# A change to a kernel

A Trainium2 kernel in raw Bass. Each change is traced through the code before it is run; then its result is given, and at the end why.

## The inputs

From the reference program:

~~~python
kernel_name = 'mk_prb_d4_jaxref_r8_6595e9'
~~~

The reference program's inputs, by name, type and shape:

~~~text
L0_attn_z: float32 [8, 256, 128]
L0_attn_wq: float32 [128, 64]
L0_attn_wk: float32 [128, 64]
L0_attn_wv: float32 [128, 64]
L0_attn_fcq_w: float32 [64, 1024]
L0_attn_fcq_b: float32 [1024]
L0_attn_fck_w: float32 [64, 1024]
L0_attn_fck_b: float32 [1024]
L0_attn_fcv_w: float32 [64, 1024]
L0_attn_fcv_b: float32 [1024]
L0_attn_fco_w: float32 [1024, 128]
L0_attn_fco_b: float32 [128]
L0_ffn_ln_g: float32 [128]
L0_ffn_ln_b: float32 [128]
L0_ffn_w_qkv_l: float32 [128, 1536]
L0_ffn_w_out_l: float32 [512, 128]
L0_ffn_null_q: float32 [128]
L0_ffn_rt_q: float32 [1, 128]
L0_ffn_rt_kv: float32 [1, 128]
L0_ffn_rms_g: float32 [128]
L0_ffn_w_q_h: float32 [128, 512]
L0_ffn_w_kv_h: float32 [128, 8, 128]
L0_ffn_null_kv: float32 [2, 8, 64]
L0_ffn_w_out_h: float32 [512, 128]
L1_attn_Wq: float32 [256, 128]
L1_attn_Wk: float32 [256, 128]
L1_attn_Wv: float32 [1024, 128]
L1_attn_Wk_enc: float32 [256, 128]
L1_attn_Wv_enc: float32 [1024, 128]
L1_attn_Wout: float32 [128, 1024]
L1_ffn_w_router: float32 [8, 128]
L1_ffn_w1: float32 [8, 128, 176]
L1_ffn_w2: float32 [8, 176, 128]
L1_ffn_w3: float32 [8, 128, 176]
L2_attn_w_qkv: float32 [384, 128]
L2_attn_w_proj: float32 [128, 128]
L2_attn_b_proj: float32 [128]
L2_ffn_Wr: float32 [128, 8]
L2_ffn_W1: float32 [8, 128, 512]
L2_ffn_W2: float32 [8, 512, 128]
L3_attn_W_in: float32 [512, 128]
L3_attn_conv_w: float32 [256, 1, 4]
L3_attn_conv_b: float32 [256]
L3_attn_W_x: float32 [33, 256]
L3_attn_A_log: float32 [256, 16]
L3_attn_D_param: float32 [256]
L3_attn_W_dt: float32 [256, 1]
L3_attn_b_dt: float32 [256]
L3_attn_W_out: float32 [128, 256]
L3_ffn_qweights: int32 [6, 128, 128]
L3_ffn_scales: float32 [6, 128, 8]
L3_ffn_biases: float32 [6, 128]
L3_ffn_lora_a: float32 [6, 32, 128]
L3_ffn_lora_b: float32 [6, 128, 32]
L3_ffn_ln_gamma: float32 [3, 128]
L3_ffn_ln_beta: float32 [3, 128]
~~~

## The kernel

This version passes the check below. Parts that the changes do not touch are left out, as marked.

~~~python
from contextlib import ExitStack, contextmanager
import numpy as np
import concourse.bass as bass
from concourse import mybir
F32 = mybir.dt.float32
I32 = mybir.dt.int32
BF16 = mybir.dt.bfloat16
ALU = mybir.AluOpType
ACT = mybir.ActivationFunctionType
AXX = mybir.AxisListType.X
BATCH, SEQ, DIM = 8, 256, 128
P = 128
TOKENS = BATCH * SEQ
TILES = TOKENS // P
SUB = SEQ // P
CHUNK = 512
CHUNKS = TOKENS // CHUNK
CT = CHUNK // P
LN_EPS = 1e-5
HEADS = 16
HD = 64
PAIRS = HEADS // 2
# ... lines 23 to 28 left out
L1_ENC = 64
L1_EPS = 1e-12
# ... lines 31 to 33 left out
QUADS = 4
# ... lines 35 to 38 left out
SLOT_WIDTH = P + 2
SLOT_CHUNK, CHUNK_RING = 4, 3
# ... lines 41 to 44 left out
PART_ROWS = 32
# ... lines 46 to 50 left out
def signals(nc, *names):
    held = ExitStack()
    turn = 1 - RETIRED[0][0] if RETIRED else 0
    sems = {n: held.enter_context(nc.semaphore(f"{n}_{turn}")) for n in names}
    yield Names(**sems)
    for _, earlier in RETIRED:
        earlier.close()
    RETIRED[:] = [(turn, held)]
    for s in sems.values():
        nc.sync.sem_clear(s)
class Steps:
    def __init__(self, engine, sem):
        self.engine, self.sem, self.n = engine, sem, 0
# ... lines 64 to 290 left out
    before, early, late = [], [[] for _ in range(SEQS * PAIRS + 4)], [[] for _ in range(SEQS * PAIRS + 4)]
# ... lines 292 to 295 left out
        values = [("values", q, i) for i in range(2 * SUB if ffn else 1)] + [("null_scores", q, 0)] * ffn
        for i, job in enumerate(values):
# ... lines 298 to 301 left out
def pair_attention_stage(nc, k, b, c, fills=()):
# ... lines 303 to 305 left out
    YB, TA, OB, JB = 3, 4, 6, 7
    before, early, late = pair_jobs(ffn)
    steps = range(U + 4)
    order = before + [job for u in steps for job in early[u] + late[u]]
    number = {job: i for i, job in enumerate(order)}
    inputs = 2 if ffn else 1
    jb = k.psum[JB]
    def by_act(job):
        what, _, i = job
# ... lines 315 to 332 left out
        def wait_saved(engine, job):
            engine.wait_ge(s.act_saved_job if by_act(job) else s.dve_saved_job, saved_count(job))
        def wait_made(engine, job):
            engine.wait_ge(s.job_made, number[job] + 1)
# ... lines 337 to 409 left out
                def weigh_values(u):
                    q, p = u // PAIRS, u % PAIRS
                    pe.wait_ge(s.turned_saved, 2 * (u + 1))
                    if p == 0:
                        for i in range(2 * SUB - 2, 2 * SUB) if ffn else range(1):
                            wait_saved(pe, ("values", q, i))
                    if u >= 1:
                        pe.wait_ge(s.out_saved, u)
                    for kt in range(SUB):
                        for j in range(2):
                            last = nc.tensor.matmul(k.psum[OB][HD * j:HD * (j + 1), 0:SEQ], c.value(q, 2 * p + j, kt),
                                                    k.probsT[:, 2 * (u % PAIR_TBUF) + j, kt, :], start=(kt == 0), stop=(kt == SUB - 1))
                    last.then_inc(s.values_weighed, 1)
# ... lines 423 to 570 left out
                def normalise(u):
                    dve.wait_ge(s.probs_ready, 2 * SUB * (u + 1))
                    if nulled(u):
                        n = nulled_count(u)
                        dve.wait_ge(s.null_exps, n)
                        nc.vector.tensor_tensor(k.pair_sum[:, u % 2, :], k.pair_sum[:, u % 2, :], k.null_exp[:, u % 2, :], ALU.add).then_inc(s.sums_ready, 1)
                        dve.wait_ge(s.sums_ready, n)
                    nc.vector.reciprocal(k.pair_recip[:, u % 2, :], k.pair_sum[:, u % 2, :]).then_inc(s.recip_ready, 1)
                    dve.wait_ge(s.recip_ready, u + 1)
                    for j in range(2):
                        for t in range(SUB):
                            piece = k.probs[:, 2 * (u % PAIR_BUF) + j, t, :]
                            i = SUB * j + t
                            nc.vector.tensor_scalar(piece, piece, k.pair_recip[:, u % 2, i:i + 1], None, ALU.mult).then_inc(s.probs_normed, 1)
                    if nulled(u):
                        if u % PAIRS == PAIRS // 2 and u >= PAIRS:
                            wait_made(dve, ("null_probs", u // PAIRS - 1, 0))
                        h = 2 * (u % PAIRS) - PAIRS
                        nc.vector.tensor_tensor(k.null_probs[:, :, h:h + 2].rearrange("p t j -> p j t"), four(k.null_exp[:, u % 2, :]),
                                                four(k.pair_recip[:, u % 2, :]), ALU.mult).then_inc(s.null_weights, 1)
# ... lines 591 to 704 left out
    tiles = slice(TILES // 2 * half, TILES // 2 * (half + 1))
# ... lines 706 to 800 left out
    before = [("straight", 0, 0), ("swapped", 0, 0), ("straight", 0, 1), ("swapped", 0, 1)]
# ... lines 802 to 814 left out
def narrow_attention_stage(nc, k, w):
    N = QUADS * BATCH
    T_AFTER, V_AFTER = 4, 5
    SEND_FROM, PER_TURN = 11, 3
    OB, JB = 6, 7
    steps = range(N + 9)
    before, pre, early, late = narrow_jobs()
    order = before + [job for g in steps for job in pre[g] + early[g] + late[g]]
    number = {job: i for i, job in enumerate(order)}
# ... lines 824 to 832 left out
        at = 2 * CHUNK * ring(use, half)
# ... lines 834 to 836 left out
    def rows_of(j):
        return slice(PART_ROWS * j, PART_ROWS * (j + 1))
    with signals(nc, "rows_sent", "first_loaded", "weights_loaded", "gate_step", "cleared", "centred", "exped", "marked", "slots_found", "rows_copied", "job_made", "job_saved", "query_ready", "sum_ready", "keys_ready", "scores_ready", "max_taken",
                 "turned_ready", "probs_ready", "weighed", "out_saved", "recip_ready", "bias_added", "ones_set") as s:
        def wait_saved(engine, job):
            engine.wait_ge(s.job_saved, number[job] + 1)
        def wait_made(engine, job):
            engine.wait_ge(s.job_made, number[job] + 1)
        with nc.Block() as block:
# ... lines 846 to 891 left out
            def _(pe):
                def do(job):
# ... lines 894 to 921 left out
                    else:
                        if q <= BATCH:
                            for t in range(SUB):
                                at = SEQ * (q - 1) + P * t
# ... lines 926 to 931 left out
                def wait_banks(use):
                    n = use_of[use]
                    for back, half in ((1, 0), (2, 1)):
                        if n >= back:
                            kind, g = uses[n - back]
                            pe.wait_ge(s.max_taken if kind == "scores" else s.probs_ready, 2 * g + half + 1)
                def scores(g):
# ... lines 939 to 946 left out
                    last.then_inc(s.scores_ready, 1)
# ... lines 948 to 956 left out
                def weigh_values(g):
                    q, n = g // QUADS, g % QUADS
                    if n == 0:
                        wait_saved(pe, ("values_output", q + 1, 0))
                        pe.wait_ge(s.ones_set, 3)
                    pe.wait_ge(s.probs_ready, 2 * (g + 1))
                    if g >= 1:
                        pe.wait_ge(s.out_saved, g)
                    for kt in range(SUB):
                        for j in range(4):
                            h = 8 * (n // 2) + 2 * j + n % 2
                            last = nc.tensor.matmul(k.psum[OB][rows_of(j), 0:SEQ], w.padded_values[:, q % 2, kt, h, :], k.quad_probs[:, g % 2, j, kt, :],
                                                    start=(kt == 0), stop=(kt == SUB - 1))
                    last.then_inc(s.weighed, 1)
# ... lines 971 to 988 left out
            def _(act):
                def exponentials(g):
                    act.wait_ge(s.turned_ready, g + 1)
                    if g >= 2:
                        act.wait_ge(s.weighed, g - 1)
                    for half in range(2):
                        nc.scalar.activation(k.quad_probs[:, g % 2, 2 * half:2 * half + 2, :, :].rearrange("p j t n -> p (j t n)"),
                                             ring_pair(("turned", g), half), ACT.Exp).then_inc(s.probs_ready, 1)
                def save_out(g):
                    q, n = g // QUADS, g % QUADS
                    act.wait_ge(s.weighed, g + 1)
                    if q >= 2 and n == 0:
                        wait_made(act, ("out_turn", q - 2, 1))
                    nc.scalar.activation(k.outT[:, q % 2, n, :], k.psum[OB][:, 0:SEQ], ACT.Copy).then_inc(s.out_saved, 1)
                for g in steps:
# ... lines 1004 to 1009 left out
                    if g == NARROW_GATE.exp:
                        act.wait_ge(s.centred, 1)
                        nc.scalar.activation(k.gate[:, :, :], k.gate[:, :, :], ACT.Exp).then_inc(s.exped, 1)
            @block.vector
            def _(dve):
                def do(job):
# ... lines 1016 to 1018 left out
                    if what == "counts":
                        ins = nc.vector.tensor_copy(k.count_parts[:, :], jb[:, 0:2 * P])
                    elif what in ("straight", "swapped"):
# ... lines 1022 to 1026 left out
                        ins = nc.vector.tensor_tensor(dst[:, m % 2, :, :], jb[:, :].rearrange("p (i n) -> p i n", i=2), table[:, :, :], ALU.mult)
                    elif what == "max_turn":
                        dve.wait_ge(s.query_ready, 2 * (q + 1))
                        if q >= 1:
                            dve.wait_ge(s.turned_ready, QUADS * q)
                        ins = nc.vector.tensor_tensor(k.shifted_query[:, :, :], k.query[:, q % 2, :, :], jb[:, :].rearrange("p (i n) -> p i n", i=2), ALU.add)
                    elif what == "out_turn":
                        n = SUB * q + i
                        turned = jb[:, :].rearrange("p (g j c) -> p g j c", g=QUADS, c=PART_ROWS)
                        nc.vector.reciprocal(k.quad_recip[:, i, :, :], turned[:, :, :, L2_D]).then_inc(s.recip_ready, 1)
                        if q >= 1 and i == 0:
                            wait_made(dve, ("y_turn", q - 1, 0))
                        dve.wait_ge(s.recip_ready, n + 1)
                        ins = nc.vector.tensor_tensor(k.mix[:, i, :].rearrange("p (g j d) -> p g j d", g=QUADS, d=L2_D), turned[:, :, :, 0:L2_D],
                                                      k.quad_recip[:, i, :, :].unsqueeze(3).to_broadcast([P, QUADS, 4, L2_D]), ALU.mult)
                    elif what == "y_turn":
                        ins = nc.vector.tensor_copy(k.yT[:, 0, :], jb[:, 0:SEQ])
                    else:
                        if q <= BATCH:
                            if q == 1:
                                dve.wait_ge(s.ones_set, 3)
                            if q >= 3:
                                dve.wait_ge(s.weighed, QUADS * (q - 2))
                            ins = nc.vector.tensor_copy(w.padded_values[:, (q - 1) % 2, :, :, 0:L2_D],
                                                        jb[:, SEQ:2 * SEQ].rearrange("p (t h d) -> p t h d", t=SUB, d=L2_D))
                        if q >= 3:
                            dve.wait_ge(s.bias_added, 1)
                            rows = k.x[:, SUB * (q - 3):SUB * (q - 2), :]
                            ins = nc.vector.tensor_tensor(rows, rows, jb[:, 0:SEQ].rearrange("p (t n) -> p t n", t=SUB), ALU.add)
                    ins.then_inc(s.job_saved, 1)
                def maxima(g, half):
                    q, n = g // QUADS, g % QUADS
                    dve.wait_ge(s.scores_ready, g + 1)
                    if n == 0 and q >= 2:
                        wait_made(dve, ("max_turn", q - 2, 0))
                    into = k.row_max[:, q % 2, n // 2, :, :].rearrange("p t (j c) -> p j t c", c=PART_ROWS)[:, 2 * half:2 * half + 2, :, 16 + n % 2]
# ... lines 1063 to 1082 left out
def taylor_jobs():
    N = QUADS * BATCH
    slots = [[[] for _ in range(N + 4)] for _ in range(3)]
    first = [("query_keys", 0, 0), ("enc_keys", 0, 0), ("query_keys", 0, 1)]
    for q in range(BATCH):
        g = QUADS * (q - 1)
        jobs = [(0, 0, ("query_keys", q, 0)), (0, 1, ("enc_keys", q, 0)), (1, 0, ("values", q, 0)), (1, 1, ("values", q, 1)), (2, 0, ("values", q, 2)),
                (2, 1, ("values", q, 3)), (3, 0, ("enc_values", q, 0)), (3, 1, ("query_keys", q, 1))]
        for step, slot, job in jobs:
            if q >= 1:
# ... lines 1093 to 1125 stand in the diff
        def wait_made(engine, job):
            engine.wait_ge(s.job_made, number[job] + 1)
        with nc.Block() as block:
# ... lines 1129 to 1140 stand in the diff
                pool.wait_ge(s.slots_found, 1)
                pool.wait_ge(s.rows_copied, 2)
                for t in range(2 * TILES):
                    pool.wait_ge(s.scores_ready, TAYLOR_GATE.finish + t // 2)
                    send_rows(nc, k, w, s, t)
            @block.sync
            def _(sp):
                load_first_chunks(nc, k, w, sp, s)
            @block.tensor
            def _(pe):
                def do(job):
                    what, q, i = job
                    n = number[job]
# ... lines 1154 to 1156 left out
                    if n >= filling:
                        wait_saved(pe, order[n - 1])
                    tokens, encoded = k.xnT[:, SEQ * q:SEQ * (q + 1)], k.xnT[:, SEQ * q:SEQ * q + L1_ENC]
                    if what == "counts":
                        pe.wait_ge(s.marked, 2)
# ... lines 1162 to 1164 left out
                    elif what == "query_keys":
                        for j, weight in enumerate((w.w_q, w.w_k)):
                            last = nc.tensor.matmul(jb[:, SEQ * j:SEQ * (j + 1)], weight[:, P * i:P * (i + 1)], tokens, start=True, stop=True)
                    elif what == "enc_keys":
                        for j in range(2):
                            last = nc.tensor.matmul(jb[:, L1_ENC * j:L1_ENC * (j + 1)], w.w_k_enc[:, P * j:P * (j + 1)], encoded, start=True, stop=True)
                    elif what == "values":
                        t, half = i // 2, i % 2
                        last = nc.tensor.matmul(jb[:, :], tokens[:, P * t:P * (t + 1)], w.w_v[:, CHUNK * half:CHUNK * (half + 1)], start=True, stop=True)
# ... lines 1174 to 1186 stand in the diff
                                                        start=(o == 0), stop=(o == PAIRS - 1))
                    last.then_inc(s.job_made, 1)
                def scores(g):
                    q, n = g // QUADS, g % QUADS
                    wait_saved(pe, ("query_keys", q, n // 2))
                    if n == 0:
                        wait_saved(pe, ("enc_keys", q, 0))
                    if g >= 1:
                        pe.wait_ge(s.squared, 3 * g)
                    for j in range(4):
                        query = w.query[rows_of(j), q % 2, n, :]
                        nc.tensor.matmul(k.psum[j][:, 0:SEQ], w.kT[rows_of(j), q % 2, n // 2, 0:P], query, start=True, stop=True)
                    for j in range(4):
                        query = w.query[rows_of(j), q % 2, n, :]
# ... lines 1201 to 1230 stand in the diff
                for g in steps:
                    if g < N:
                        scores(g)
# ... lines 1234 to 1244 stand in the diff
            def _(act):
                def do(job):
                    what, q, i = job
                    if not by_act(job):
                        return
                    wait_made(act, job)
                    jb = job_bank(job)
                    if what == "values":
# ... lines 1253 to 1267 stand in the diff
                    if g >= 2:
                        act.wait_ge(s.weighed, 2 * (g - 1))
# ... lines 1270 to 1292 stand in the diff
            @block.vector
            def _(dve):
                def do(job):
                    what, q, i = job
                    if by_act(job):
                        return
                    wait_made(dve, job)
                    jb = job_bank(job)
                    if what == "counts":
                        ins = nc.vector.tensor_copy(k.count_parts[:, :], jb[:, 0:2 * P])
                    elif what == "query_keys":
                        if q >= 2:
                            dve.wait_ge(s.scores_ready, QUADS * (q - 1))
                        for one in range(2):
                            nc.vector.tensor_scalar(w.query[:, q % 2, 2 * i + one, :], jb[:, 0:SEQ], k.head16[:, one:one + 1], None, ALU.mult)
                        ins = nc.vector.tensor_copy(w.kT[:, q % 2, i, :], jb[:, SEQ:2 * SEQ])
                    elif what == "enc_keys":
                        if q >= 2:
                            dve.wait_ge(s.scores_ready, QUADS * (q - 1))
                        ins = nc.vector.tensor_copy(w.k_encT[:, q % 2, :, :].rearrange("p c n -> p (c n)"), jb[:, 0:2 * L1_ENC])
                    else:
                        rows = k.x[:, SUB * q:SUB * (q + 1), :]
                        ins = nc.vector.tensor_tensor(rows, rows, jb[:, 0:SEQ].rearrange("p (t n) -> p t n", t=SUB), ALU.add)
                    ins.then_inc(s.dve_saved_job, 1)
                def finish_kernel(g):
                    for c in range(2):
                        dve.wait_ge(s.squared, 3 * g + c + 1)
                        A = w.kernel[:, g % 2, 2 * c:2 * c + 2, :]
                        nc.vector.scalar_tensor_tensor(A, A, 1.0, w.causal[:, :].unsqueeze(1).to_broadcast([P, 2, WIDE]), ALU.add, ALU.mult)\
                            .then_inc(s.kernel_ready, 1)
# ... lines 1323 to 1340 stand in the diff
                for g in steps:
# ... lines 1342 to 1354 stand in the diff
                        wait_saved(dve, ("counts", 0, 0))
                    gate_at_step(nc, k, w, dve, s, gating, g, TAYLOR_GATE, False)
def send_rows(nc, k, w, s, n):
    r, t = n // TILES, n % TILES
    nc.gpsimd.indirect_dma_start(out=w.slots, out_offset=bass.IndirectOffsetOnAxis(ap=k.slot[:, r, t:t + 1], axis=0),
                                 in_=w.rows[:, t, :], in_offset=None).then_inc(s.rows_sent, 16)
def load_first_chunks(nc, k, w, sp, s):
    for dst, name in w.expert_loads:
        nc.sync.dma_start(dst, k.dram[name]).then_inc(s.weights_loaded, 16)
    sp.wait_ge(s.weights_loaded, 16 * len(w.expert_loads))
    sp.wait_ge(s.rows_sent, 16 * 2 * TILES)
    for c in range(CHUNK_RING):
        nc.sync.dma_start(w.ring[:, c, :, :], w.slots[P * SLOT_CHUNK * c:P * SLOT_CHUNK * (c + 1), :].rearrange("(j p) n -> p j n", p=P))\
            .then_inc(s.first_loaded, 16)
    sp.wait_ge(s.first_loaded, 16 * CHUNK_RING)
def sparse_experts_stage(nc, k, w, gated):
    N, CHUNKS_ALL = SLOT_TILES, (SLOT_TILES + SLOT_CHUNK - 1) // SLOT_CHUNK
    WIDE = w.up_width
    FC = 2 if gated else L2_FC
    with signals(nc, "loaded_0", "loaded_1", "loaded_2", "padded", "row_turned", "row_saved", "up_made", "silu_ready", "hidden_ready", "hidden_turned",
# ... lines 1375 to 1382 left out
        with nc.Block() as block:
            @block.sync
            def _(sp):
                for c in range(CHUNK_RING, CHUNKS_ALL):
# ... lines 1387 to 1389 left out
                    first = P * SLOT_CHUNK * c
# ... lines 1391 to 1394 left out
                for c in range(CHUNKS):
                    for r in range(2):
                        first = TOKENS * r + CHUNK * c
# ... lines 1398 to 1440 left out
            def _(act):
                def save_row(i):
# ... lines 1443 to 1445 left out
                    nc.scalar.activation(w.row_T[:, i % 2, :], k.psum[i % 2][:, 0:P], ACT.Copy).then_inc(s.row_saved, 1)
                save_row(0)
                for i in range(N + 2):
# ... lines 1449 to 1460 left out
                    if 0 <= i - 2 < N:
# ... lines 1462 to 1465 left out
                        nc.scalar.activation(w.y_rows[:, j % 4, :], k.psum[6 + j % 2][:, 0:P], ACT.Copy).then_inc(s.y_saved, 1)
# ... lines 1467 to 1510 left out
def ssm_prepare_stage(nc, k, w):
    with signals(nc, "cleared", "x_made", "x_saved", "x_tapped", "z_made", "z_saved", "conv_made", "ssm_ready", "proj_made", "proj_saved", "dt_made",
                 "dt_biased", "dt_folded", "dt_exped", "dt_logged", "decay_exped", "dve_step", "conv_step", "lora_made", "linear_made", "linear_turned",
                 "linear_saved", "b_made", "c_stored") as s:
        def cols(g):
# ... lines 1516 to 1688 left out
def ssm_scan_stage(nc, k, w):
# ... lines 1690 to 1692 left out
    PER_Q = L3_N * L3_DC
# ... lines 1694 to 1838 left out
def quantised_ffn_stage(nc, k, w, out):
    BLOCKS = L3_LIN // 2
    UNITS = BLOCKS * CHUNKS
    with signals(nc, "first_made", "biased", "dve_step", "moments_ready", "rstd_ready", "scales_ready", "normed", "turned", "gelu_ready", "second_made",
# ... lines 1843 to 1849 left out
        with nc.Block() as block:
# ... lines 1851 to 1907 left out
            def _(act):
# ... lines 1909 to 1912 left out
                def normalise(u):
                    act.wait_ge(s.scales_ready, u // 2 + 1)
                    for j in range(CT):
                        t = CT * (u % CHUNKS) + j
                        nc.scalar.activation(w.y[:, t, :], w.y[:, t, :], ACT.Identity, scale=k.rstd[:, t:t + 1],
                                             bias=w.shift[:, t:t + 1]).then_inc(s.normed, 1)
                def gelu(u):
# ... lines 1920 to 1923 left out
                    nc.scalar.activation(w.gelu[:, u % 2, :], k.psum[4 + u % 2][:, :], ACT.Gelu, scale=w.gamma[:, blk:blk + 1],
                                         bias=w.beta[:, blk:blk + 1]).then_inc(s.gelu_ready, 1)
# ... lines 1926 to 1933 left out
            def _(dve):
# ... lines 1935 to 1946 left out
                def moments(i):
# ... lines 1948 to 1952 left out
                    if i >= 2:
                        dve.wait_ge(s.normed, 2 * CT * (i - 1))
                    step.add(nc.vector.tensor_scalar(k.rstd[:, tiles], k.moments[:, tiles, 1], LN_EPS, None, ALU.add))
                    step.wait()
                    nc.vector.reciprocal(k.rstd[:, tiles], k.rstd[:, tiles]).then_inc(s.moments_ready, 1)
                def scales(i):
                    tiles = couple_tiles(i)
                    dve.wait_ge(s.rstd_ready, i + 1)
                    if i >= 2:
                        dve.wait_ge(s.normed, 2 * CT * (i - 1))
# ... lines 1963 to 1972 left out
                def add_rows(g):
                    dve.wait_ge(s.h_turned, g + 1)
                    rows = k.x[:, chunk_tiles(g), :]
                    nc.vector.tensor_tensor(rows, rows, k.psum[g][:, :].rearrange("p (t n) -> p t n", t=CT), ALU.add).then_inc(s.x_added, 1)
# ... lines 1977 to 2015 left out
def layer3(nc, k, d, out):
    with ExitStack() as held:
        def sb(name, shape, dt=F32):
            return held.enter_context(nc.sbuf_tensor(name, shape, dt))
# ... lines 2020 to 2043 left out
        with ExitStack() as ffn:
# ... lines 2045 to 2047 left out
            w.shift = ffn.enter_context(nc.sbuf_tensor("shift", [P, TILES], F32))
            quantised_ffn_stage(nc, k, w, out)
def layer0(nc, k, d):
    with ExitStack() as held:
        def sb(name, shape):
            return held.enter_context(nc.sbuf_tensor(name, shape, F32))
        w = Names(
            cols=sb("norm_cols", [P, 3]), inT=sb("in_T", [HD, 3, P]), fc=sb("fc", [HD, 3, HEADS * HD]), fused=sb("fused", [P, 2, HEADS * HD]),
# ... lines 2056 to 2069 left out
        layer_norm_stage(nc, k, loads, first=d["x"])
        layer0_prepare_stage(nc, k, w)
        main = Names(
            kind="l0", w=w, wq=lambda p: w.fused[:, 0, P * p:P * (p + 1)], wk=lambda p: w.fused[:, 1, P * p:P * (p + 1)],
            value=lambda q, h, kt: k.values[:, q % 2, kt, 0:HD], wo=lambda o: w.wo_folded[:, o, :])
# ... lines 2075 to 2078 left out
        routed = Names(
            kind="l0ffn", w=w, wq=lambda p: of(p, 0), wk=lambda p: of(p, 1), wv=lambda half: (w.qkv_h if half else w.qkv_l)[:, 2, :],
            value=lambda q, h, kt: k.values[:, q % 2, kt, HD * h:HD * (h + 1)], wo=lambda o: (w.wo_l if o < 4 else w.wo_h)[:, o % 4, :])
        pair_attention_stage(nc, k, 0, routed, fills=(k.slots_1, k.slots_2))
def use_experts_buffers(k, w, width):
# ... lines 2084 to 2088 left out
    values = k.values[:, :, :, :].rearrange("p i t n -> p (i t n)")
    w.hid_T = values[:, 0:2 * CHUNK].rearrange("p (i n) -> p i n", i=2)
    w.y_rows = values[:, 2 * CHUNK:3 * CHUNK].rearrange("p (i n) -> p i n", i=4)
    w.picked = k.keys[:, :, :].rearrange("p h n -> p (h n)").rearrange("p (r t n) -> p r t n", r=2, t=TILES)
    w.dest = k.dest
def layer1(nc, k, d):
    with ExitStack() as held:
        def sb(name, shape):
            return held.enter_context(nc.sbuf_tensor(name, shape, F32))
        w = Names(
            w_q=sb("w_q", [P, 256]), w_k=sb("w_k", [P, 256]), w_k_enc=sb("w_k_enc", [P, 256]), w_v=sb("w_v", [P, 1024]),
            w_v_enc=sb("w_v_enc", [P, 1024]), w_out=sb("w_out", [P, PAIRS, P]), router=sb("router1", [P, L1_E]),
# ... lines 2101 to 2112 stand in the diff
            (w.w_q[:, :], "w_q1"), (w.w_k[:, :], "w_k1"), (w.w_k_enc[:, :], "w_k_enc1"), (w.w_v[:, :], "w_v1"), (w.w_v_enc[:, :], "w_v_enc1"),
            (w.w_out[:, :, :], "w_out1"), (w.causal[:, :], "causal"), (k.counting[:, :], "counting"), (k.routing[:, :], "routing"))]
        layer_norm_stage(nc, k, loads, router=(w.router[:, :], d["router1"]))
        taylor_attention_stage(nc, k, w)
        sparse_experts_stage(nc, k, w, True)
def layer2(nc, k, d):
    with ExitStack() as held:
        def sb(name, shape):
            return held.enter_context(nc.sbuf_tensor(name, shape, F32))
        w = Names(
            w_rot=sb("w_rot", [P, 8, P]), w_v=sb("w_v2", [P, P]), wo=sb("wo2", [P, P]), obias=sb("obias2", [P, P]), head_rows=sb("head_rows", [P, 4]),
            router=sb("router2", [P, L2_E]), up=sb("up2", [P, L2_E * L2_F]), up_width=L2_F, down=sb("down2", [P, L2_E * L2_F]),
            padded_values=sb("padded_values", [P, 2, SUB, HEADS, 32]), ring=sb("ring2", [P, CHUNK_RING, SLOT_CHUNK, SLOT_WIDTH]),
            slots=k.slots_2, found=k.found_2, rows=sb("rows2", [P, TILES, SLOT_WIDTH]))
# ... lines 2127 to 2132 left out
def build(nc, d, out):
    with ExitStack() as held:
        def sb(name, shape, dt=F32):
            return held.enter_context(nc.sbuf_tensor(name, shape, dt))
        k = Names(
            dram=d, slots_1=nc.dram_tensor("slots_1", (SLOTS, SLOT_WIDTH), F32, kind="Internal").ap(),
            slots_2=nc.dram_tensor("slots_2", (SLOTS, SLOT_WIDTH), F32, kind="Internal").ap(),
            found_1=nc.dram_tensor("found_1", (2 * TOKENS + SLOTS, P), F32, kind="Internal").ap(),
            found_2=nc.dram_tensor("found_2", (2 * TOKENS + SLOTS, P), F32, kind="Internal").ap(),
            c_rows=nc.dram_tensor("c_rows", (L3_N, TOKENS), F32, kind="Internal").ap(), scratch=nc.dram_tensor("scratch", (BATCH, SEQ), F32, kind="Internal").ap(),
            psum_all=held.enter_context(nc.psum_tensor("psum_all", [P, 8 * CHUNK], F32)),
# ... lines 2144 to 2158 left out
        k.psum = [k.psum_all[:, CHUNK * i:CHUNK * (i + 1)] for i in range(8)]
        k.banks = k.psum_all[:, :].rearrange("p (b n) -> p b n", n=CHUNK)
# ... lines 2161 to 2199 left out
        for _, earlier in RETIRED:
            earlier.close()
        RETIRED.clear()
def rows_first(a, n):
    return a.reshape(n, P, -1).transpose(1, 0, 2)
def lay_out(i):
# ... lines 2206 to 2225 left out
    for h in range(PAIRS):
        rows = slice(HD * (h % 2), HD * (h % 2 + 1))
# ... lines 2228 to 2235 left out
    a["logk"] = np.log(np.array([[KQ]] * BATCH + [[KKV]] * BATCH, f))
# ... lines 2237 to 2239 left out
    for j in range(2):
        for half in range(2):
            window[HD * j + half, 64 * half:64 * (half + 1)] = 1.0
            for t in range(SUB):
                window[HD * j + half, P + SEQ * t:P + SEQ * (t + 1)] = np.where(abs(2 * t + half - token // 64) <= 1, 0.0, -2.0 ** 127)
# ... lines 2245 to 2247 left out
    a["head16"] = (r[:, None] // L1_FD % 2 == np.arange(2)).astype(f)
    inv = (f(1.0) / f(10000.0) ** (np.arange(0, L2_D, 2, dtype=f) / f(L2_D))).astype(f)
    angle = (token.astype(f)[None, :] * inv[r % L2_D % 4][:, None]).astype(f)
    sign = np.where(r % L2_D < 4, -1.0, 1.0)[:, None]
    scale = np.array([L2_D ** -0.5, 1.0])[None, :, None]
    a["rot_cos"] = (np.cos(angle.astype(np.float64))[:, None, :] * scale).astype(f)
    a["rot_sin"] = ((sign * np.sin(angle.astype(np.float64)))[:, None, :] * scale).astype(f)
# ... lines 2255 to 2261 stand in the diff
    down = z((L1_E, 2 * P, P), f)
    down[:, :L1_H] = i["L1_ffn_w2"]
    a["down1"] = rows_first(down.reshape(-1, P), 2 * L1_E).reshape(P, -1)
    a["counting"] = np.concatenate([(r[None, :] >= r[:, None]).astype(f), np.ones((P, P), f)], 1)
    carry = np.ones((L1_E, TILES), f)
    carry[:, 0] = 0.0
    row_of = [np.arange(L1_E), np.ones(L1_E), P * np.arange(TILES), carry.reshape(-1), np.arange(SLOT_TILES)]
# ... lines 2269 to 2275 left out
    a["causal"] = np.concatenate([tri, np.ones((P, P), f), tri], 1)
    w = i["L2_attn_w_qkv"].reshape(3, HEADS, L2_D, P)
    straight, swapped = [0, 2, 4, 6, 1, 3, 5, 7], [1, 3, 5, 7, 0, 2, 4, 6]
    w_rot = z((P, 2, 2, 2, 4, PART_ROWS), f)
    for turn, half, n, j, one in np.ndindex(2, 2, 2, 4, 2):
        w_rot[:, turn, half, n, j, L2_D * one:L2_D * (one + 1)] = w[n, 8 * half + 2 * j + one][swapped if turn else straight].T
    a["w_rot"] = w_rot.reshape(P, 8, P)
    row = r % PART_ROWS
# ... lines 2284 to 2309 left out
def kernel(**inputs):
# ... lines 2311 to 2320 left out
~~~

## The check

Each version is built for the chip and then run in the instruction-level simulator with its race detector on. The run must end, and the outputs must be finite and agree with the reference within bounds. A version can fail by a data race, a semaphore race, a deadlock, NaN or inf, wrong values, a read of memory that it has not written, or a refusal by the build. The simulator fills memory that was never written with NaN and refuses most reads of bytes that still belong to an earlier tile.

## Change 1, to the kernel above

~~~diff
--- before.py
+++ after.py
@@ -1093,33 +1093,31 @@
                 slots[slot][g + step].append(job)
             elif job not in first:
                 slots[0][0].append(job)
-        for n in range(QUADS):
-            slots[2][QUADS * q + n + 2].append(("y_turn", q, n))
-        slots[0][QUADS * q + 6].insert(0, ("output", q, 0))
+        slots[0][QUADS * q + (8 if q + 1 < BATCH else 5)].insert(0, ("output", q, 0))
     slots[2][TAYLOR_GATE.count].append(("counts", 0, 0))
     return first, slots
 def taylor_attention_stage(nc, k, w):
     N = QUADS * BATCH
     steps = range(N + 4)
     WIDE = SEQ + P
-    EB, OB, JB = 4, 6, 7
-    ob = k.psum[OB]
-    V1 = HD + 1
+    EB, AB, DB, JB = 4, 5, 6, 7
+    HALF = HD // 2
+    enc_scores = k.psum[EB].rearrange("p (c n) -> p c n", c=2)
     before, slots = taylor_jobs()
     order = before + [job for g in steps for slot in slots for job in slot[g]]
     number = {job: i for i, job in enumerate(order)}
     filling = len(before) + len(slots[0][0])
     def job_bank(job):
-        return k.psum[OB if number[job] < filling and (filling - number[job]) % 2 == 0 else JB]
+        return k.psum[DB if number[job] < filling and (filling - number[job]) % 2 == 0 else JB]
     def by_act(job):
-        return job[0] in ("values", "enc_values", "y_turn")
+        return job[0] in ("values", "enc_values")
     def saved_count(job):
         return sum(by_act(j) == by_act(job) for j in order[:number[job] + 1])
     def rows_of(j):
         return slice(PART_ROWS * j, PART_ROWS * (j + 1))
     def kernel_of(g, j):
         return w.kernel[:, g % 2, j, :]
-    with signals(nc, "rows_sent", "first_loaded", "weights_loaded", "gate_step", "cleared", "centred", "exped", "marked", "slots_found", "rows_copied", "job_made", "act_saved_job", "dve_saved_job", "scores_ready", "squared", "kernel_ready", "weighed", "product_saved", "norm_ready", "recip_ready",
+    with signals(nc, "rows_sent", "first_loaded", "weights_loaded", "gate_step", "cleared", "centred", "exped", "marked", "slots_found", "rows_copied", "job_made", "act_saved_job", "dve_saved_job", "scores_ready", "squared", "kernel_ready", "weighed", "norm_ready", "recip_ready",
                  "normed", "background") as s:
         def wait_saved(engine, job):
             engine.wait_ge(s.act_saved_job if by_act(job) else s.dve_saved_job, saved_count(job))
@@ -1129,12 +1127,12 @@
             @block.gpsimd
             def _(pool):
                 low, high = slice(0, L1_ENC), slice(L1_ENC, P)
-                nc.gpsimd.memset(w.values1[:, :, :, :, HD:V1], 1.0).then_inc(s.background, 1)
-                for n, (rows, cols, value) in enumerate(((low, slice(HD, V1), 1.0), (high, slice(V1 + HD, 2 * V1), 1.0), (low, slice(V1, 2 * V1), 0.0),
-                                                         (high, slice(0, V1), 0.0))):
-                    pool.wait_ge(s.background, n + 1)
-                    nc.gpsimd.memset(w.v_enc[rows, :, :, cols], value).then_inc(s.background, 1)
-                pool.wait_ge(s.background, 5)
+                for n, (part, value) in enumerate(((w.ones[:, 0, :], 1.0), (w.ones[low, 1, :], 1.0), (w.ones[high, 1, :], 0.0), (w.ones[low, 2, :], 0.0),
+                                                   (w.ones[high, 2, :], 1.0), (w.v_enc[low, :, :, 1, :], 0.0), (w.v_enc[high, :, :, 0, :], 0.0))):
+                    if n:
+                        pool.wait_ge(s.background, n)
+                    nc.gpsimd.memset(part, value).then_inc(s.background, 1)
+                pool.wait_ge(s.background, 7)
                 nc.gpsimd.memset(k.gate_cmp[:, :, :, :], 0.0).then_inc(s.cleared, 1)
                 nc.gpsimd.tensor_copy(w.rows[:, :, P], gate_consts(k)[5]).then_inc(s.rows_copied, 1)
                 nc.gpsimd.tensor_copy(w.rows[:, :, 0:P], k.xn[:, :, :]).then_inc(s.rows_copied, 1)
@@ -1174,13 +1172,8 @@
                     elif what == "enc_values":
                         for j in range(2):
                             last = nc.tensor.matmul(jb[L1_ENC * j:L1_ENC * (j + 1), :], encoded, w.w_v_enc[:, CHUNK * j:CHUNK * (j + 1)], start=True, stop=True)
-                    elif what == "y_turn":
-                        pe.wait_ge(s.normed, 2 * (QUADS * q + i + 1))
-                        for c in range(2):
-                            for t in range(SUB):
-                                last = nc.tensor.transpose(jb[:, SEQ * c + P * t:SEQ * c + P * (t + 1)], w.y[:, i % 2, c, t, :], k.ident[:, :])
                     else:
-                        wait_saved(pe, ("y_turn", q, QUADS - 1))
+                        pe.wait_ge(s.normed, QUADS * (q + 1))
                         for t in range(SUB):
                             for o in range(PAIRS):
                                 last = nc.tensor.matmul(jb[:, P * t:P * (t + 1)], k.outT[:, q % 2, o, P * t:P * (t + 1)], w.w_out[:, o, :],
@@ -1201,30 +1194,36 @@
                         nc.tensor.matmul(k.psum[j][:, SEQ:WIDE], w.kT[rows_of(j), q % 2, n // 2, P:2 * P], query[:, P:2 * P], start=True, stop=True)
                     for j in range(4):
                         query = w.query[rows_of(j), q % 2, n, :]
-                        last = nc.tensor.matmul(k.psum[EB + j // 2][L1_ENC * (j % 2):L1_ENC * (j % 2 + 1), 0:SEQ], w.k_encT[rows_of(j), q % 2, n // 2, :], query,
+                        last = nc.tensor.matmul(enc_scores[L1_ENC * (j % 2):L1_ENC * (j % 2 + 1), j // 2, :], w.k_encT[rows_of(j), q % 2, n // 2, :], query,
                                                 start=True, stop=True)
                     last.then_inc(s.scores_ready, 1)
-                def weigh(g, c):
+                def add_up(g, into, of_enc, of_keys, first):
+                    for j in range(4):
+                        nc.tensor.matmul(into[rows_of(j), :], of_enc(j), w.kernel_enc[:, g % 2, j // 2, :], start=first, stop=False)
+                    for kt, keys, queries in ((0, slice(0, SEQ), slice(0, SEQ)), (1, slice(SEQ, WIDE), slice(P, SEQ))):
+                        for j in range(4):
+                            last = nc.tensor.matmul(into[rows_of(j), queries], of_keys(j, kt), kernel_of(g, j)[:, keys], start=False, stop=(kt == 1))
+                    return last
+                def weigh_ones(g):
                     q, n = g // QUADS, g % QUADS
-                    o = 2 * n + c
-                    if g == 0 and c == 0:
+                    if g == 0:
                         wait_saved(pe, order[filling - 2])
-                    if n == 0 and c == 0:
+                        pe.wait_ge(s.background, 7)
+                    pe.wait_ge(s.kernel_ready, 3 * (g + 1))
+                    if g >= 1:
+                        pe.wait_ge(s.norm_ready, g)
+                    add_up(g, k.psum[DB][:, 0:SEQ], lambda j: w.ones[:, 1 + j % 2, :], lambda j, kt: w.ones[:, 0, :], True).then_inc(s.weighed, 1)
+                def weigh_values(g):
+                    q, n = g // QUADS, g % QUADS
+                    if n == 0:
                         wait_saved(pe, ("enc_values", q, 0))
                         wait_saved(pe, ("values", q, 3))
-                        pe.wait_ge(s.background, 5)
-                    pe.wait_ge(s.kernel_ready, 3 * (g + 1))
-                    if 2 * g + c >= 1:
-                        pe.wait_ge(s.product_saved, 2 * g + c)
-                    for t in range(SUB):
-                        nc.tensor.matmul(ob[:, 2 * V1 * t:2 * V1 * (t + 1)], w.kernel_enc[:, g % 2, c, P * t:P * (t + 1)], w.v_enc[:, q % 2, o, :],
-                                         start=(t == 0), stop=False)
-                    for j in range(2):
-                        h = 8 * (n // 2) + 4 * c + 2 * j + n % 2
-                        kernel = kernel_of(g, 2 * c + j)
-                        for t, kt, at in ((0, 0, 0), (1, 0, P), (1, 1, SEQ)):
-                            last = nc.tensor.matmul(ob[:, 2 * V1 * t + V1 * j:2 * V1 * t + V1 * (j + 1)], kernel[:, at:at + P], w.values1[:, q % 2, kt, h, :],
-                                                    start=False, stop=(j == 1 and kt == 1))
+                    if g >= 1:
+                        pe.wait_ge(s.normed, g)
+                    for half in range(2):
+                        cols = slice(HALF * half, HALF * (half + 1))
+                        last = add_up(g, k.psum[AB][:, SEQ * half:SEQ * (half + 1)], lambda j: w.v_enc[:, q % 2, 2 * n + j // 2, j % 2, cols],
+                                      lambda j, kt: w.values1[:, q % 2, kt, 8 * (n // 2) + 2 * j + n % 2, cols], half == 0)
                     last.then_inc(s.weighed, 1)
                 for job in before:
                     do(job)
@@ -1234,11 +1233,11 @@
                     for job in slots[0][g]:
                         do(job)
                     if 0 <= g - 1 < N:
-                        weigh(g - 1, 0)
+                        weigh_ones(g - 1)
                     for job in slots[1][g]:
                         do(job)
                     if 0 <= g - 1 < N:
-                        weigh(g - 1, 1)
+                        weigh_values(g - 1)
                     for job in slots[2][g]:
                         do(job)
             @block.scalar
@@ -1253,15 +1252,11 @@
                         if q >= 2 and i == 0:
                             act.wait_ge(s.weighed, 2 * QUADS * (q - 1))
                         t, half = i // 2, i % 2
-                        ins = nc.scalar.activation(w.values1[:, q % 2, t, PAIRS * half:PAIRS * (half + 1), 0:HD], jb[:, :].rearrange("p (h d) -> p h d", d=HD),
+                        ins = nc.scalar.activation(w.values1[:, q % 2, t, PAIRS * half:PAIRS * (half + 1), :], jb[:, :].rearrange("p (h d) -> p h d", d=HD),
                                                    ACT.Copy)
-                    elif what == "enc_values":
-                        nc.scalar.activation(w.v_enc[0:L1_ENC, q % 2, :, 0:HD], jb[0:L1_ENC, :].rearrange("p (o d) -> p o d", d=HD), ACT.Copy)
-                        ins = nc.scalar.activation(w.v_enc[L1_ENC:P, q % 2, :, V1:V1 + HD], jb[L1_ENC:P, :].rearrange("p (o d) -> p o d", d=HD), ACT.Copy)
                     else:
-                        if q >= 2 and i == 0:
-                            wait_made(act, ("output", q - 2, 0))
-                        ins = nc.scalar.activation(k.outT[:, q % 2, 2 * i:2 * i + 2, :].rearrange("p o n -> p (o n)"), jb[:, :], ACT.Copy)
+                        nc.scalar.activation(w.v_enc[0:L1_ENC, q % 2, :, 0, :], jb[0:L1_ENC, :].rearrange("p (o d) -> p o d", d=HD), ACT.Copy)
+                        ins = nc.scalar.activation(w.v_enc[L1_ENC:P, q % 2, :, 1, :], jb[L1_ENC:P, :].rearrange("p (o d) -> p o d", d=HD), ACT.Copy)
                     ins.then_inc(s.act_saved_job, 1)
                 def square(g):
                     act.wait_ge(s.scores_ready, g + 1)
@@ -1270,23 +1265,15 @@
                     for c in range(2):
                         nc.scalar.activation(w.kernel[:, g % 2, 2 * c:2 * c + 2, :], k.banks[:, 2 * c:2 * c + 2, 0:WIDE], ACT.Square, scale=0.25, bias=1.0)\
                             .then_inc(s.squared, 1)
-                    nc.scalar.activation(w.kernel_enc[:, g % 2, :, :], k.banks[:, EB:EB + 2, 0:SEQ], ACT.Square, scale=0.25, bias=1.0).then_inc(s.squared, 1)
-                def save_product(g, c):
-                    n = 2 * g + c
-                    act.wait_ge(s.weighed, n + 1)
-                    if n >= 2:
-                        act.wait_ge(s.normed, n - 1)
-                    nc.scalar.activation(w.product[:, c, :], ob[:, 0:4 * V1], ACT.Copy).then_inc(s.product_saved, 1)
+                    nc.scalar.activation(w.kernel_enc[:, g % 2, :, :], enc_scores, ACT.Square, scale=0.25, bias=1.0).then_inc(s.squared, 1)
                 for job in before:
                     do(job)
                 for g in steps:
                     if g < N:
                         square(g)
-                    for c, slot in enumerate(slots):
+                    for slot in slots:
                         for job in slot[g]:
                             do(job)
-                        if c < 2 and 0 <= g - 1 < N:
-                            save_product(g - 1, c)
                     if g == TAYLOR_GATE.exp:
                         act.wait_ge(s.centred, 1)
                         nc.scalar.activation(k.gate[:, :, :], k.gate[:, :, :], ACT.Exp).then_inc(s.exped, 1)
@@ -1323,18 +1310,19 @@
                     dve.wait_ge(s.squared, 3 * g + 3)
                     E = w.kernel_enc[:, g % 2, :, :]
                     nc.vector.tensor_scalar(E, E, 1.0, None, ALU.add).then_inc(s.kernel_ready, 1)
-                def normalise(g, c):
-                    n = 2 * g + c
-                    dve.wait_ge(s.product_saved, n + 1)
-                    parts = w.product[:, c, :].rearrange("p (t j d) -> p t j d", t=SUB, d=V1)
-                    nc.vector.tensor_scalar(w.norm[:, n % 2, :, :], parts[:, :, :, HD], 2 * L1_EPS, None, ALU.add).then_inc(s.norm_ready, 1)
-                    dve.wait_ge(s.norm_ready, n + 1)
-                    nc.vector.reciprocal(w.recip[:, n % 2, :, :], w.norm[:, n % 2, :, :]).then_inc(s.recip_ready, 1)
-                    if g >= 2:
-                        wait_made(dve, ("y_turn", (g - 2) // QUADS, (g - 2) % QUADS))
-                    dve.wait_ge(s.recip_ready, n + 1)
-                    nc.vector.tensor_tensor(w.y[:, g % 2, c, :, :].rearrange("p t (j d) -> p t j d", j=2), parts[:, :, :, 0:HD],
-                                            w.recip[:, n % 2, :, :].unsqueeze(3).to_broadcast([P, SUB, 2, HD]), ALU.mult).then_inc(s.normed, 1)
+                def invert(g):
+                    dve.wait_ge(s.weighed, 2 * g + 1)
+                    nc.vector.tensor_scalar(w.norm[:, g % 2, :], k.psum[DB][:, 0:SEQ], 2 * L1_EPS, None, ALU.add).then_inc(s.norm_ready, 1)
+                    dve.wait_ge(s.norm_ready, g + 1)
+                    nc.vector.reciprocal(w.recip[:, g % 2, :], w.norm[:, g % 2, :]).then_inc(s.recip_ready, 1)
+                def normalise(g):
+                    q, n = g // QUADS, g % QUADS
+                    dve.wait_ge(s.weighed, 2 * (g + 1))
+                    if q >= 2 and n == 0:
+                        wait_made(dve, ("output", q - 2, 0))
+                    dve.wait_ge(s.recip_ready, g + 1)
+                    nc.vector.tensor_tensor(k.outT[:, q % 2, 2 * n:2 * n + 2, :], k.psum[AB][:, :].rearrange("p (a n) -> p a n", a=2),
+                                            w.recip[:, g % 2, :].unsqueeze(1).to_broadcast([P, 2, SEQ]), ALU.mult).then_inc(s.normed, 1)
                 gating = Steps(dve, s.gate_step)
                 for job in before:
                     do(job)
@@ -1342,13 +1330,13 @@
                     for job in slots[0][g]:
                         do(job)
                     if 0 <= g - 1 < N:
-                        normalise(g - 1, 0)
+                        invert(g - 1)
                     for job in slots[1][g]:
                         do(job)
                     if g < N:
                         finish_kernel(g)
                     if 0 <= g - 1 < N:
-                        normalise(g - 1, 1)
+                        normalise(g - 1)
                     for job in slots[2][g]:
                         do(job)
                     if g == TAYLOR_GATE.counted:
@@ -2101,12 +2089,11 @@
             up=sb("up1", [P, L1_E * 2 * L1_H]), up_width=2 * L1_H, down=sb("down1", [P, L1_E * 2 * P]), ring=sb("ring1", [P, CHUNK_RING, SLOT_CHUNK, SLOT_WIDTH]),
             slots=k.slots_1, found=k.found_1, rows=k.probs[:, :, :, :].rearrange("p i t n -> p (i t n)")[:, 0:TILES * SLOT_WIDTH].rearrange("p (t n) -> p t n", n=SLOT_WIDTH), causal=sb("causal", [P, SEQ + P]),
             kT=k.probsT[:, 0:2, :, :], query=k.keys[:, 0:2 * QUADS, :].rearrange("p (q i) n -> p q i n", q=2), k_encT=sb("k_encT", [P, 2, 2, L1_ENC]),
-            v_enc=sb("v_enc", [P, 2, PAIRS, 2 * (HD + 1)]), values1=sb("values1", [P, 2, SUB, HEADS, HD + 1]),
+            v_enc=sb("v_enc", [P, 2, PAIRS, 2, HD]), values1=sb("values1", [P, 2, SUB, HEADS, HD]), ones=sb("ones1", [P, 3, HD // 2]),
             kernel=k.values[:, :, :, :].rearrange("p i t n -> p (i t n)")[:, 0:2 * 4 * (SEQ + P)].rearrange("p (g j n) -> p g j n", g=2, j=4),
             kernel_enc=k.values[:, :, :, :].rearrange("p i t n -> p (i t n)")[:, 2 * 4 * (SEQ + P):2 * 4 * (SEQ + P) + 4 * SEQ]
             .rearrange("p (g c n) -> p g c n", g=2, c=2),
-            y=k.keys[:, 2 * QUADS:2 * QUADS + 4, :].rearrange("p (g c) (t n) -> p g c t n", g=2, t=SUB),
-            product=sb("product1", [P, 2, 4 * (HD + 1)]), norm=sb("norm", [P, 2, SUB, 2]), recip=sb("recip1", [P, 2, SUB, 2]))
+            norm=sb("norm", [P, 2, SEQ]), recip=sb("recip1", [P, 2, SEQ]))
         use_experts_buffers(k, w, 2 * P)
         w.expert_loads = ((w.up[:, :], "up1"), (w.down[:, :], "down1"))
         loads = [(dst, d[name]) for dst, name in (
@@ -2255,7 +2242,8 @@
     for n, m in (("w_q1", "Wq"), ("w_k1", "Wk"), ("w_k_enc1", "Wk_enc"), ("w_v1", "Wv"), ("w_v_enc1", "Wv_enc")):
         a[n] = i[f"L1_attn_{m}"].T
     by_pair = [8 * half + 4 * c + 2 * j + one for half in range(2) for one in range(2) for c in range(2) for j in range(2)]
-    a["w_out1"] = rows_first(i["L1_attn_Wout"].T.reshape(HEADS, HD, P)[by_pair].reshape(HEADS * HD, P), PAIRS)
+    of_quad = [[8 * (n // 2) + 2 * j + n % 2 for j in range(4)] for n in range(QUADS)]
+    a["w_out1"] = rows_first(i["L1_attn_Wout"].T.reshape(HEADS, 2, HD // 2, P)[of_quad].transpose(0, 2, 1, 3, 4).reshape(HEADS * HD, P), PAIRS)
     a["w_v_enc1"] = a["w_v_enc1"].reshape(P, HEADS, HD)[:, by_pair[0::2] + by_pair[1::2]].reshape(P, HEADS * HD)
     a["router1"] = i["L1_ffn_w_router"].T
     a["up1"] = np.concatenate([i["L1_ffn_w1"], i["L1_ffn_w3"]], 2).transpose(1, 0, 2).reshape(P, -1)
~~~

### Trace

1. Hunks in order.
- `taylor_jobs`: the `y_turn` jobs go; `output` moves to slot 0 of step 4q+8, or 4q+5 for the last q.
- Stage head: banks become EB=4, AB=5, DB=6, JB=7; `enc_scores` views bank 4 as two 256-column halves. `product_saved` goes.
- Pool: seven memsets on `w.ones` and `w.v_enc`, counted by `background`.
- PE: `output` waits on `normed`; encoder scores go into `enc_scores`; `weigh` becomes `weigh_ones` (DB) and `weigh_values` (AB).
- ACT: values and encoder values go to new shapes; `square` reads `enc_scores`; `save_product` goes.
- DVE: `invert` and `normalise` read PSUM directly and write `w.norm`, `w.recip`, `k.outT`.
- Buffers: `ones`, `norm`, `recip` new or resized; `y` and `product` gone. Host: `w_out1` rows reordered.

2. Does the job order still hold? For q=0 `output` stands at step 8, for q=6 at 32, for q=7 at 33; the lists have 36 entries. `normalise(4q+3)` runs at step 4q+4, and the last, `normalise(31)`, at step 32. `output` waits `pe.wait_ge(s.normed, QUADS * (q + 1))`, and `normed` now gains one per g, so for q=0 the value is 4 and for q=7 it is 32. Each count comes from an earlier step than its job.

3. Is `outT` overwritten early? `normalise(8)` (q=2, n=0) waits `wait_made(dve, ("output", q - 2, 0))`. That output is issued by the PE at step 8, slot 0, while `normalise(8)` runs at step 9. The general case is step 4q against 4q+1, so the wait closes the reuse without a cycle.

4. Pool: n=0 has no wait, n=1..6 wait `background` 1..6, the total is 7, and the PE waits 7 at g=0. `ones` plane 0 is all 1; plane 1 is 1 on partitions 0–63 and 0 above; plane 2 is the reverse. All three planes are written. `v_enc[low, ..., 1, :]` and `v_enc[high, ..., 0, :]` are zeroed by Pool, while ACT writes low/0 and high/1, so the bytes are disjoint and every byte has a writer. `values1` lost its ones column, and ACT now writes all 64 columns.

5. Semaphore counts. `weighed` is 2g+1 after `weigh_ones(g)` and 2g+2 after `weigh_values(g)`. `invert` waits 2g+1, `normalise` 2(g+1), `square` for g>=2 waits 2(g-1). At g=2 that is 2, the whole of g=0, which frees `kernel[0]`. `values` at q=2 waits 8, which is all of q=0. `weigh_ones(g)` waits `norm_ready` g, and that increment sits on the only read of its sums in DB. `weigh_values(g)` waits `normed` g, on the read of AB. Both banks are read before they are rewritten.

6. Could it deadlock? At step g the PE needs `squared` 3g from step g-1, then `kernel_ready` 3g from DVE step g-1, then `norm_ready` g-1 from `invert(g-2)` and `normed` g-1 from `normalise(g-2)`, both at DVE step g-1. DVE at step g needs `weighed` 2g-1, then `squared` up to 3g+3; ACT needs `scores_ready` g+1 and `weighed` 2(g-1). At g=0, 1, 16 and 32 every wait points backwards or to something issued earlier in the step. No cycle appears.

7. Filling jobs on bank 6: the last has number `filling-2`, and `weigh_ones(0)` waits `wait_saved(pe, order[filling - 2])`. The fills' own earlier waits are in left-out lines, which the diff does not change. The handover to DB is covered.

8. Accumulation flags. In `weigh_values`, half 0 uses start=True on each quadrant j, clearing the bits of bank 5 in that quadrant. Half 1 starts with False on columns 256:512, whose bits are then clear, so it overwrites and the later keys add. The Trainium skill's PSUM page gives this idiom for groups on disjoint columns. Keys at kt=0 cover queries 0:256 and at kt=1 add to 128:256 from kernel columns 256:384. The `stop` flag has no effect on hardware by that page.

9. Layout: AB row 32j+d, column 256*half+query, holds head 8(n//2)+2j+n%2, dim 32*half+d. `w_out1` becomes (n, half, j, d), so its slab 2n+half matches `outT[:, q % 2, 2 * n:2 * n + 2, :]`. `v_enc` index 2n+j//2 with half j%2 gives the same head through `by_pair`. The denominator is replicated on 32 rows, in line with `recip`. The values come out right.

10. DVE operands: one PSUM input each, fp32, all starting at partition 0. `norm` and `recip` have waits between write and read; slot reuse is two steps apart and later waits cover it. Space: v_enc -128, values1 -256, ones +384, product -2080, norm and recip +4032, a net of +1952 bytes per partition. The total is in left-out lines.

11. Encoder scores in one bank: what do the four matmuls write? Before, the target was `k.psum[EB + j // 2]`: j=0,1 in bank 4, quadrants 0–1 and 2–3; j=2,3 the same in bank 5. Now `enc_scores[L1_ENC * (j % 2):..., j // 2, :]` puts j=0 at bank 4, partitions 0–63, columns 0:256, and j=2 at bank 4, partitions 0–63, columns 256:512. j=1 and j=3 pair up the same way on partitions 64–127.

12. Are j=0 and j=2 one row tile? The stationary is `w.k_encT[rows_of(j), ...]`, the moving is `w.query[rows_of(j), ...]`, with `PART_ROWS` 32: j=0 uses rows 0–31, j=2 rows 64–95. These are different row tiles of one tiling mode, and no wait stands between the four matmuls, only one `then_inc` after the last.

13. Does PE queue order suffice? The TensorE page says row-tiled matmuls run concurrently, starting about 4 ns apart. At 256 columns, j=0 is still streaming when j=2 begins. The PSUM page says two TensorE writes from different row tiles of one tiling mode into one bank × quadrant raise a collision, even at other columns. Completion in program order does not separate them. Main scores use one bank per j and do not share; `weigh_ones` and `weigh_values` contract over 128 rows. The collision is confined to `enc_scores`, from g=0 on.

14. Weighing: waits, layout and job order close. A fault is the unordered pair j=0/j=2 (and j=1/j=3) in bank 4, present at every step. Whether the detector tracks row tiles within one engine is not printed, which leaves room for a pass. The forecast is a PSUM bank conflict at the first `scores(0)`.

Verdict before the run: it fails with a data race (chance of passing: 42 in 100).

### Result

The version failed with a data race.

~~~text
PsumBankConflict: PSUM bank conflict (core 0): PE WRITE(psum_all) and the earlier PE WRITE(psum_all) both use PSUM bank 4, partitions 0-31, and nothing orders them: the earlier instruction is PE instruction #2882 and engine PE is only synchronized with PE instructions through #2871. PSUM collision: two Tensor Engine matmuls from different row tiles (stationary operands at SBUF partitions 0 and 64, tiling mode 32x64) write the same PSUM bank quadrant (partitions 0-63 and 0-63) without ordering. The PE array runs different row tiles of one tiling mode concurrently; on trn2 this is NRT error 1004 (PSUM_COLLISION) at 4 or more fp32 columns per matmul and silently wrong sums at 1-2 columns.
Prior Instruction I-9741 :  PE Matmult out=[dt.float32@psum_all_set+2048:[[4096, 64], [1, 256]]] in=[dt.float32@keys_set:[[4096, 32], [1, 256]], dt.float32@k_encT_set:[[256, 32], [1, 64]]] start_tensor_calc=True stop_tensor_calc=True tile_size=(32, 64) tile_position=(0, 0) 
Current Instruction I-9743 :  PE Matmult out=[dt.float32@psum_all_set+2304:[[4096, 64], [1, 256]]] in=[dt.float32@keys_set+262144:[[4096, 32], [1, 256]], dt.float32@k_encT_set+16384:[[256, 32], [1, 64]]] start_tensor_calc=True stop_tensor_calc=True tile_size=(32, 64) tile_position=(64, 0) 
~~~

## Why change 1 failed

Another version passed the same check. Against the failing version (the hunks that bear on the fault; 2 others are left out):

~~~diff
--- before.py
+++ after.py
@@ -1117,7 +1117,7 @@
         return slice(PART_ROWS * j, PART_ROWS * (j + 1))
     def kernel_of(g, j):
         return w.kernel[:, g % 2, j, :]
-    with signals(nc, "rows_sent", "first_loaded", "weights_loaded", "gate_step", "cleared", "centred", "exped", "marked", "slots_found", "rows_copied", "job_made", "act_saved_job", "dve_saved_job", "scores_ready", "squared", "kernel_ready", "weighed", "norm_ready", "recip_ready",
+    with signals(nc, "rows_sent", "first_loaded", "weights_loaded", "gate_step", "cleared", "centred", "exped", "marked", "slots_found", "rows_copied", "job_made", "act_saved_job", "dve_saved_job", "enc_started", "scores_ready", "squared", "kernel_ready", "weighed", "norm_ready", "recip_ready",
                  "normed", "background") as s:
         def wait_saved(engine, job):
             engine.wait_ge(s.act_saved_job if by_act(job) else s.dve_saved_job, saved_count(job))
@@ -1186,23 +1186,25 @@
                         wait_saved(pe, ("enc_keys", q, 0))
                     if g >= 1:
                         pe.wait_ge(s.squared, 3 * g)
-                    for j in range(4):
-                        query = w.query[rows_of(j), q % 2, n, :]
-                        nc.tensor.matmul(k.psum[j][:, 0:SEQ], w.kT[rows_of(j), q % 2, n // 2, 0:P], query, start=True, stop=True)
-                    for j in range(4):
-                        query = w.query[rows_of(j), q % 2, n, :]
-                        nc.tensor.matmul(k.psum[j][:, SEQ:WIDE], w.kT[rows_of(j), q % 2, n // 2, P:2 * P], query[:, P:2 * P], start=True, stop=True)
-                    for j in range(4):
-                        query = w.query[rows_of(j), q % 2, n, :]
-                        last = nc.tensor.matmul(enc_scores[L1_ENC * (j % 2):L1_ENC * (j % 2 + 1), j // 2, :], w.k_encT[rows_of(j), q % 2, n // 2, :], query,
-                                                start=True, stop=True)
+                    def encoded_scores(j):
+                        return nc.tensor.matmul(enc_scores[L1_ENC * (j % 2):L1_ENC * (j % 2 + 1), j // 2, :], w.k_encT[rows_of(j), q % 2, n // 2, :],
+                                                w.query[rows_of(j), q % 2, n, :], start=True, stop=True)
+                    encoded_scores(0)
+                    encoded_scores(1).then_inc(s.enc_started, 1)
+                    for keys, queries in ((slice(0, P), slice(0, SEQ)), (slice(P, 2 * P), slice(P, SEQ))):
+                        for j in (2, 3, 0, 1):
+                            nc.tensor.matmul(k.psum[j][:, keys.start // P * SEQ:][:, 0:queries.stop - queries.start], w.kT[rows_of(j), q % 2, n // 2, keys],
+                                             w.query[rows_of(j), q % 2, n, queries], start=True, stop=True)
+                    pe.wait_ge(s.enc_started, g + 1)
+                    encoded_scores(2)
+                    last = encoded_scores(3)
                     last.then_inc(s.scores_ready, 1)
-                def add_up(g, into, of_enc, of_keys, first):
+                def add_up(g, into, of_enc, of_keys, first, last_part):
                     for j in range(4):
                         nc.tensor.matmul(into[rows_of(j), :], of_enc(j), w.kernel_enc[:, g % 2, j // 2, :], start=first, stop=False)
                     for kt, keys, queries in ((0, slice(0, SEQ), slice(0, SEQ)), (1, slice(SEQ, WIDE), slice(P, SEQ))):
                         for j in range(4):
-                            last = nc.tensor.matmul(into[rows_of(j), queries], of_keys(j, kt), kernel_of(g, j)[:, keys], start=False, stop=(kt == 1))
+                            last = nc.tensor.matmul(into[rows_of(j), queries], of_keys(j, kt), kernel_of(g, j)[:, keys], start=False, stop=(last_part and kt == 1))
                     return last
                 def weigh_ones(g):
                     q, n = g // QUADS, g % QUADS
~~~

The fault is in `enc_scores[L1_ENC * (j % 2):L1_ENC * (j % 2 + 1), j // 2, :]`. It puts j=0 and j=2 both on partitions 0–63 of bank 4, at columns 0:256 and 256:512. Their stationary operands come from `rows_of(j)`, partitions 0 and 64, so they are different row tiles.

The PE issues j=0, 1, 2, 3 with no wait between them. I-9741 writes at `psum_all_set+2048` with tile position (0, 0). I-9743 writes at `psum_all_set+2304` with tile position (64, 0). The message says PE is synchronized with itself only through #2871, short of #2882. The pair j=1 and j=3 has the same shape; the message does not name it.

The earlier kernel used `k.psum[EB + j // 2]`, which put j=2 and j=3 in bank 5. The two matmuls left in one bank wrote disjoint quadrants.

The rule that different row tiles of one tiling mode must not write one bank quadrant unordered comes from the PSUM page and the message.

The repair puts `.then_inc(s.enc_started, 1)` on the j=1 matmul and `pe.wait_ge(s.enc_started, g + 1)` before j=2. By the TensorE page matmuls complete in program order, so j=1's increment covers j=0 too. That cures the overlap. A chip would be harmed: both sources give error 1004 at four or more columns, and this matmul has 256.

The trace in hindsight. The forecast was right. Step 12 decided it: rows 0–31 against 64–95 with no wait between.

Step 13 is false in "even at other columns" as the PSUM page's words about row tiles: the page says that of two different engines, and of row tiles only bank × quadrant. The message supplies the case, starts 2048 and 2304.

Step 14 is false in "present at every step": `if g < N` runs `scores` in 32 of the 36 steps.

The result settles step 14's doubt whether the detector tracks row tiles within one engine. Steps 7 and 10 leave the filling jobs' waits and the space total to left-out lines.

To carry over. When matmul outputs are moved into fewer PSUM banks, list bank, quadrants, tiling mode and stationary start partition for each matmul, and look for a completion wait or an explicit drain between any two that share a bank quadrant from different row tiles of one tiling mode, even at disjoint columns.
